# A change to a kernel

A Trainium2 kernel in Tile. Each change is traced through the code before it is run; then its result is given, and at the end why.

## The inputs

The reference program's inputs, by name, type and shape:

~~~text
L0_attn_query: float32 [2, 1024, 128]
L0_attn_Wq: float32 [128, 128]
L0_attn_Wk: float32 [128, 128]
L0_attn_Wv: float32 [128, 128]
L0_attn_Wo: float32 [128, 128]
L0_attn_lambda_q1: float32 [4]
L0_attn_lambda_k1: float32 [4]
L0_attn_lambda_q2: float32 [4]
L0_attn_lambda_k2: float32 [4]
L0_attn_subln_w: float32 [8]
L0_ffn_W1: float32 [512, 128]
L0_ffn_b1: float32 [512]
L0_ffn_W2: float32 [128, 512]
L0_ffn_b2: float32 [128]
L0_ffn_scale: float32 []
L0_c: float32 [2, 128]
L0_wmod: float32 [128, 768]
L1_attn_wq_w: float32 [128, 128]
L1_attn_wq_b: float32 [128]
L1_attn_wk_w: float32 [128, 128]
L1_attn_wk_b: float32 [128]
L1_attn_wv_w: float32 [128, 128]
L1_attn_wv_b: float32 [128]
L1_attn_wo_w: float32 [128, 128]
L1_attn_wo_b: float32 [128]
L1_ffn_W_r: float32 [128, 128]
L1_ffn_W_k: float32 [128, 128]
L1_ffn_W_v: float32 [128, 128]
L1_ffn_mu_r: float32 [128]
L1_ffn_mu_k: float32 [128]
L1_c: float32 [2, 128]
L1_wmod: float32 [128, 768]
L2_attn_w_kv_down: float32 [128, 128]
L2_attn_w_kv_up: float32 [128, 2048]
L2_attn_w_q: float32 [128, 1024]
L2_attn_w_out: float32 [1024, 128]
L2_ffn_router_w: float32 [64, 128]
L2_ffn_e_bias: float32 [64]
L2_ffn_gate_w: float32 [64, 128, 64]
L2_ffn_up_w: float32 [64, 128, 64]
L2_ffn_down_w: float32 [64, 64, 128]
L2_ffn_sh_gate_w: float32 [128, 256]
L2_ffn_sh_up_w: float32 [128, 256]
L2_ffn_sh_down_w: float32 [256, 128]
L2_c: float32 [2, 128]
L2_wmod: float32 [128, 768]
L3_attn_Wq: float32 [128, 128]
L3_attn_Wk: float32 [128, 128]
L3_attn_Wv: float32 [128, 128]
L3_attn_Wo: float32 [128, 128]
L3_attn_norm_const: float32 [1, 16, 1, 1]
L3_ffn_W1: float32 [512, 128]
L3_ffn_b1: float32 [512]
L3_ffn_W2: float32 [128, 512]
L3_ffn_b2: float32 [128]
L3_ffn_scale: float32 []
L3_c: float32 [2, 128]
L3_wmod: float32 [128, 768]
~~~

## The kernel

This version passes the check below.

~~~python
import math
from contextlib import ExitStack
import numpy as np
import concourse.bass as bass
import concourse.tile as tile
from concourse import bass_utils, mybir
from concourse.masks import make_identity
F32 = mybir.dt.float32
BF = mybir.dt.bfloat16
F16 = mybir.dt.float16
I32 = mybir.dt.int32
AF = mybir.ActivationFunctionType
ALU = mybir.AluOpType
AX = mybir.AxisListType
NOSYNC = mybir.DependencyInfo(mybir.DependencyClass.NoSync, mybir.DependencyReason.DATA)
NB = 2
T = 1024
C = 128
NT = T // 128
LAMBDA_INIT = float(0.8 - 0.6 * np.exp(-0.3 * 12))
NEG = -1.0e30
NP2 = 34
LEAD = (0.3, 0.3, 0.0)
class Net:
    def __init__(self, ctx, tc, ins, out, stop=99):
        self.tc, self.nc, self.I, self.out, self.stop = tc, tc.nc, ins, out, stop
        P = lambda name, bufs, **k: ctx.enter_context(tc.tile_pool(name=name, bufs=bufs, **k))
        self.cp = P("const", 1)
        self.wk = P("work", 1)
        self.psA = P("psA", 3, space=bass.MemoryType.PSUM)
        self.psV = P("psV", 2, space=bass.MemoryType.PSUM)
        self.psS = P("psS", 3, space=bass.MemoryType.PSUM)
        self.dr = P("dr", 2, space=bass.MemoryType.DRAM)
        self.n = 0
    def uid(self, s):
        self.n += 1
        return f"{s}_{self.n}"
    def const(self, shape, dt=F32, tag="c"):
        name = self.uid(tag)
        return self.cp.tile(shape, dt, tag=name, name=name)
    def work(self, shape, dt, tag, bufs=2):
        return self.wk.tile(shape, dt, tag=tag, name=self.uid(tag), bufs=bufs)
    def f4(self, shape=None, dt=F32):
        return self.work(shape or [128, T], dt, "f4", 20)
    def f2(self, shape=None, dt=F32):
        return self.work(shape or [128, 512], dt, "f2", 6)
    def rsm(self, shape, dt=F32):
        return self.work(shape, dt, "rs", 6)
    def rtile(self, shape):
        return self.work(shape, F32, "rt", 4)
    def h2(self, dt=BF):
        return self.work([128, T], dt, "h2", 22)
    def A(self, dt=F32, n=512):
        return self.psA.tile([128, n], dt, tag="A", name=self.uid("A"))
    def S(self, dt=F32, n=512):
        return self.psS.tile([128, n], dt, tag="S", name=self.uid("S"))
    def V(self):
        return self.psV.tile([128, 512], F32, tag="V", name=self.uid("V"))
    def load(self, name, shape=None, dt=F32):
        ap = self.I[name]
        t = self.const(list(shape or ap.shape), dt, tag=name)
        self.nc.sync.dma_start(t, ap)
        return t
    def load_bc(self, name, parts=128):
        ap = self.I[name]
        n = ap.shape[-1]
        t = self.const([parts, n], F32, tag=name)
        self.nc.sync.dma_start(t, ap.to_broadcast([parts, n]))
        return t
    def mm(self, *a, **k):
        return self.nc.tensor.matmul(*a, **k)
    def chain(self, instrs):
        for p, q in zip(instrs, instrs[1:]):
            self.tc.add_manual_dep(q.ins, p.ins.name, NOSYNC, reason="order")
    def weave(self, *gens):
        live = [[g, n, 0, lim] for g, n, lim in gens]
        while live:
            e = min(live, key=lambda e: (e[2] + 0.5) / e[1])
            if e[3] is not None and e[2] >= e[3]:
                live.remove(e)
                continue
            try:
                next(e[0])
                e[2] += 1
            except StopIteration:
                live.remove(e)
    @staticmethod
    def run(gen):
        for _ in gen:
            pass
    def rsqrt(self, out, v, shape, tag, eps=None, mul=None, floor=None):
        nc = self.nc
        def mk(dt, k):
            return self.rsm(shape, dt) if shape[1] > 64 else self.work(shape, dt, tag + k, 2)
        w = mk(F32, "w")
        if floor is not None:
            nc.vector.tensor_scalar(w, v, floor, None, ALU.max)
        else:
            nc.vector.tensor_scalar(w, v, 1.0 if mul is None else mul, eps, ALU.mult, ALU.add)
        u = mk(F32, "u")
        nc.vector.tensor_scalar(u, w, -0.5, None, ALU.mult)
        sh = mk(I32, "s")
        nc.vector.tensor_scalar(sh, w.bitcast(I32), 1, None, ALU.logical_shift_right)
        nc.vector.tensor_scalar(out.bitcast(I32), sh, -1, 0x5F3759DF, ALU.mult, ALU.add)
        t = mk(F32, "t")
        for _ in range(3):
            nc.vector.tensor_tensor(t, out, out, ALU.mult)
            nc.vector.tensor_tensor(t, t, u, ALU.mult)
            nc.vector.scalar_tensor_tensor(out, t, 1.5, out, ALU.add, ALU.mult)
    def setup(self):
        nc, I = self.nc, self.I
        self.x = []
        for b in range(NB):
            xt = self.const([128, NT, C], F32, tag=f"x{b}")
            nc.sync.dma_start(xt, I["x"][b].rearrange("(t p) c -> p t c", p=128))
            self.x.append(xt)
        self.ident = self.const([128, 128], F32, tag="ident")
        make_identity(nc, self.ident)
        self.identb = self.const([128, 128], BF, tag="identb")
        nc.vector.tensor_copy(self.identb, self.ident)
        self.identh = self.const([128, 128], F16, tag="identh")
        nc.vector.tensor_copy(self.identh, self.ident)
        self.ones = self.const([128, 64], F32, tag="ones")
        nc.gpsimd.memset(self.ones, 1.0)
        cT = self.load("cT")
        self.sc = self.const([128, 8], F32, tag="sc")
        nc.scalar.activation(self.sc, cT, AF.Silu)
        self.modS, self.G = {}, {}
        self.mod(0)
        self.vP = []
        for b in range(NB):
            v = self.const([128, NT, 168], F32, tag=f"vP{b}")
            nc.gpsimd.memset(v.rearrange("p a b -> p (a b)"), 1.0)
            self.vP.append(v)
        self.maskk = self.load("maskk")
    def mod(self, l):
        nc, sc = self.nc, self.sc
        wm = self.f4([128, 768])
        nc.sync.dma_start(wm, self.I["wmod"][l])
        a = self.S()
        for i, j in enumerate((0, 1, 3, 4)):
            self.mm(a[:, 2 * i:2 * i + 2], wm[:, j * 128:j * 128 + 128], sc[:, 2 * l:2 * l + 2], start=True, stop=True)
        ms = self.const([128, 4, 2], F32, tag=f"mod{l}")
        nc.vector.tensor_copy(ms.rearrange("p a b -> p (a b)"), a[:, 0:8])
        for i in (1, 3):
            nc.vector.tensor_scalar(ms[:, i, :], ms[:, i, :], 1.0, None, ALU.add)
        self.modS[l] = ms
        g = self.work([128, 2, 2, 128], F32, "gate", 2)
        a = self.S()
        for b in range(NB):
            scb = self.work([128, 128], F32, "scb", 2)
            nc.vector.tensor_copy(scb, sc[:, 2 * l + b:2 * l + b + 1].to_broadcast([128, 128]))
            for i, j in enumerate((2, 5)):
                self.mm(a[:, (2 * b + i) * 128:(2 * b + i) * 128 + 128], scb, wm[:, j * 128:j * 128 + 128], start=True, stop=True)
        gf = g.rearrange("p b i c -> p (b i c)")
        sg = self.f2()
        nc.vector.tensor_scalar(sg, a, 0.0, 2.0, ALU.is_ge, ALU.mult)
        ga = self.f2()
        nc.vector.scalar_tensor_tensor(ga, sg, -1.0, a, ALU.add, ALU.mult)
        nc.vector.tensor_scalar(ga, ga, 0.25, None, ALU.max)
        nc.vector.scalar_tensor_tensor(gf, sg, -1.0, ga, ALU.add, ALU.mult)
        self.G[l] = g
    def ln(self, b, l, which):
        nc, x = self.nc, self.x[b]
        ms = self.modS[l]
        shift, scale = ms[:, 2 * which, b:b + 1], ms[:, 2 * which + 1, b:b + 1]
        st = self.work([128, NT, 6], F32, "lnst")
        mv = self.work([128, NT, 2], F32, "lnmv")
        for t in range(NT):
            nc.vector.bn_stats(st[:, t, :], x[:, t, :])
            nc.vector.bn_aggr(mv[:, t, :], st[:, t, :])
        yield
        rs = self.work([128, NT], F32, "lnrs")
        self.rsqrt(rs, mv[:, :, 1], [128, NT], "lnq", eps=1e-5)
        hT = self.f4()
        for h in range(2):
            a = self.S()
            for i in range(4):
                t = 4 * h + i
                xn = self.work([128, C], F32, "xn", 3)
                nc.vector.tensor_scalar(xn, x[:, t, :], mv[:, t, 0:1], rs[:, t:t + 1], ALU.subtract, ALU.mult)
                nc.tensor.transpose(a[:, i * 128:i * 128 + 128], xn, self.ident)
            if h == 0:
                nc.scalar.activation(hT[:, 0:512], a, AF.Identity, bias=shift, scale=scale)
            else:
                nc.vector.tensor_scalar(hT[:, 512:1024], a, scale, shift, ALU.mult, ALU.add)
            yield
        return hT
    def add_bias(self, b, l, which, bias_bc):
        nc = self.nc
        bg = self.work([128, 128], F32, "bg")
        nc.gpsimd.tensor_tensor(bg, bias_bc, self.G[l][:, b, which, :], ALU.mult)
        nc.gpsimd.tensor_tensor(self.x[b], self.x[b], bg.unsqueeze(1).to_broadcast([128, NT, 128]), ALU.add)
    def gated(self, w, l, b, which, tag="wg", nrep=1):
        o = self.work([128, nrep, 128], F32, tag)
        g = self.G[l][:, b, which, :]
        self.nc.vector.tensor_tensor(o, w, g.unsqueeze(1).to_broadcast([128, nrep, 128]), ALU.mult)
        return o
    def out_proj(self, b, actT, w):
        nc = self.nc
        n = len(actT)
        xf = self.x[b].rearrange("p t c -> p (t c)")
        for h in range(2):
            a = self.S()
            for i in range(4):
                t = 4 * h + i
                for k in range(n):
                    self.mm(a[:, i * 128:i * 128 + 128], actT[k][:, t * 128:t * 128 + 128], w[:, k, :], start=(k == 0), stop=(k == n - 1))
            s = slice(512 * h, 512 * h + 512)
            nc.vector.tensor_tensor(xf[:, s], xf[:, s], a, ALU.add)
            yield
    def proj_parts3(self, w, hT, bias, scale, nm):
        nc = self.nc
        p = [self.h2() for _ in range(3)]
        r = self.f4()
        for h in range(2):
            c = slice(512 * h, 512 * h + 512)
            a = self.A()
            self.mm(a, w, hT[:, c], start=True, stop=True)
            if bias is not None:
                nc.scalar.activation(p[0][:, c], a, AF.Identity, bias=bias)
                nc.vector.scalar_tensor_tensor(r[:, c], a, bias, p[0][:, c], ALU.add, ALU.subtract)
            else:
                nc.scalar.activation(p[0][:, c], a, AF.Copy, scale=scale)
                nc.vector.scalar_tensor_tensor(r[:, c], a, scale, p[0][:, c], ALU.mult, ALU.subtract)
            nc.scalar.copy(p[1][:, c], r[:, c])
            nc.vector.tensor_tensor(p[2][:, c], r[:, c], p[1][:, c], ALU.subtract)
            yield
        d = self.dr.tile([3, 128, T], BF, tag="d" + nm, name=self.uid("d" + nm))
        for i in range(3):
            nc.sync.dma_start(d[i], p[i])
        return d
    def small_attn(self, b, hT, at, wq, wk, wv, nh, qscale, qb, kb, vb, escale, keymask):
        nc, tc = self.nc, self.tc
        kd = yield from self.proj_parts3(wk, hT, kb, 1.0, "k")
        qd = yield from self.proj_parts3(wq, hT, qb, qscale, "q")
        if keymask:
            mrow = self.work([1, T], BF, "h2", 22)
            nc.vector.tensor_scalar(mrow, hT[0:1, :], 0.0, NEG, ALU.is_equal, ALU.mult)
        vP = self.vP[b]
        vPh = vP[:, :, 0:144].rearrange("p t (h d) -> p t h d", d=9)
        for h in range(2):
            a = self.A()
            for i in range(4):
                t = 4 * h + i
                self.mm(a[:, i * 128:i * 128 + 128], hT[:, t * 128:t * 128 + 128], wv, start=True, stop=True)
            av = a.rearrange("p (t h d) -> p t h d", t=4, h=16)
            if vb is None:
                nc.scalar.copy(vPh[:, 4 * h:4 * h + 4, :, 0:8], av)
            else:
                for i in range(4):
                    nc.vector.tensor_tensor(vPh[:, 4 * h + i, :, 0:8], av[:, i], vb.rearrange("p (h d) -> p h d", h=16), ALU.add)
            yield
        nx = 1 if keymask else 0
        R = nx + 2 * nh
        Km, Ke = 96 + nx, 96 + R
        mcol = 4 if keymask else 0
        def stack(g, res):
            qs = self.h2()
            ks = self.h2()
            r0 = 16 * g
            nc.gpsimd.memset(ks[96:96 + R, :], 1.0)
            nc.gpsimd.memset(qs[96:96 + R, :], 1.0)
            row = 0
            for pq, pk in ((0, 0), (0, 1), (0, 2), (1, 0), (1, 1), (2, 0)):
                nc.sync.dma_start(qs[row:row + 16, :], qd[pq, r0:r0 + 16, :])
                nc.sync.dma_start(ks[row:row + 16, :], kd[pk, r0:r0 + 16, :])
                row += 16
            if keymask:
                nc.sync.dma_start(ks[96:97, :], mrow)
            kz = []
            for j in range(nh):
                z = self.h2()
                nc.gpsimd.tensor_scalar(z[0:Ke, :], ks[0:Ke, :], self.maskk[0:Ke, mcol + j:mcol + j + 1], None, ALU.mult)
                kz.append(z)
            yield
            M = self.work([128, NT * nh, 2], F32, "M", 2)
            for t in range(NT):
                for j in range(nh):
                    for h in range(2):
                        sc = self.S()
                        self.mm(sc, qs[0:Km, t * 128:t * 128 + 128], kz[j][0:Km, 512 * h:512 * h + 512], start=True, stop=True)
                        nc.vector.tensor_reduce(M[:, t * nh + j, h:h + 1], sc, axis=AX.X, op=ALU.max, negate=True)
                        yield
            M1 = self.work([128, NT * nh], F32, "M1", 2)
            nc.vector.tensor_tensor(M1, M[:, :, 0], M[:, :, 1], ALU.min)
            MB = self.work([128, NT, R], BF, "MB", 2)
            if nx:
                nc.vector.memset(MB[:, :, 0:1], 1.0)
            mbv = MB[:, :, nx:].rearrange("p t (j two) -> p t j two", two=2)
            M1v = M1.rearrange("p (t j) -> p t j", t=NT)
            nc.vector.tensor_copy(mbv[:, :, :, 0], M1v)
            nc.vector.tensor_tensor(mbv[:, :, :, 1], M1v, mbv[:, :, :, 0], ALU.subtract)
            mt = self.S(BF, T)
            for t in range(NT):
                nc.tensor.transpose(mt[96:96 + R, t * 128:t * 128 + 128], MB[:, t, :], self.identb)
            nc.scalar.copy(qs[96:96 + R, :], mt[96:96 + R, :])
            res.append((qs, kz))
        def attend(G, res):
            heads = heads_of(G, res)
            ev = None
            last = None
            def av(acc, s, P):
                seq = []
                for j in range(4):
                    hv = heads[j][2]
                    seq.append(self.mm(acc[32 * j:32 * j + 32, :], vP[:, s, 9 * hv:9 * hv + 32], P[j // 2][:, j % 2, :], start=(s == 0), stop=(s == NT - 1)))
                self.chain(seq)
            def norm(acc, h):
                ev = self.f2()
                nc.scalar.copy(ev, acc)
                a = self.S()
                for i in range(4):
                    nc.tensor.transpose(a[:, i * 128:i * 128 + 128], ev[:, i * 128:i * 128 + 128], self.ident)
                th = slice(4 * h, 4 * h + 4)
                o = a.rearrange("p (t j d) -> p (t j) d", t=4, j=4)
                rz = self.work([128, 16], F32, "rz", 2)
                nc.vector.reciprocal(rz, o[:, :, 8])
                rzb = rz.unsqueeze(2).to_broadcast([128, 16, 8])
                if nh == 4:
                    rzp = rz.rearrange("p (r two) -> p r two", two=2)
                    nc.vector.tensor_scalar(rzp[:, :, 1], rzp[:, :, 1], self.nlam, None, ALU.mult)
                    n = self.work([128, 16, 8], F32, "on", 2)
                    nc.vector.tensor_tensor(n, o[:, :, 0:8], rzb, ALU.mult)
                    nv = n.rearrange("p (t r two) d -> p t r two d", t=4, two=2)
                    nc.vector.tensor_tensor(at[:, th, 16 * G:16 * G + 16].rearrange("p t (r d) -> p t r d", r=2), nv[:, :, :, 0, :], nv[:, :, :, 1, :], ALU.add)
                else:
                    nc.vector.tensor_tensor(at[:, th, 32 * G:32 * G + 32].rearrange("p t (j d) -> p t j d", j=4), o[:, :, 0:8].rearrange("p (t j) d -> p t j d", j=4), rz.rearrange("p (t j) -> p t j", j=4).unsqueeze(3).to_broadcast([128, 4, 4, 8]), ALU.mult)
            for h in range(2):
                acc = self.V()
                for s in range(NT):
                    P = [self.f4([128, 2, 512]) for _ in range(2)]
                    for j, (qs, kz, hv) in enumerate(heads):
                        sc = self.A()
                        self.mm(sc, kz[0:Ke, s * 128:s * 128 + 128], qs[0:Ke, 512 * h:512 * h + 512], start=True, stop=True)
                        nc.scalar.activation(P[j // 2][:, j % 2, :], sc, AF.Exp, scale=escale)
                        yield
                        if j == 1 and last is not None:
                            av(*last)
                            if s == 0:
                                norm(last[0], 0)
                    last = (acc, s, P)
            av(*last)
            norm(acc, 1)
        npg = 4 // nh
        ng = 8 // npg
        def stacks(G, res):
            for g in range(npg * G, npg * G + npg):
                yield from stack(g, res)
        def heads_of(G, res):
            hs = []
            for i, (qs, kz) in enumerate(res):
                for j in range(nh):
                    h = (npg * G + i) * nh + j
                    hs.append((qs, kz[j], h // 2 if nh == 4 else h))
            return hs
        return stacks, attend
    def attn_out(self, b, at, w):
        nc = self.nc
        aT = self.f4()
        for h in range(2):
            a = self.S()
            for i in range(4):
                nc.tensor.transpose(a[:, i * 128:i * 128 + 128], at[:, 4 * h + i, :], self.ident)
            nc.scalar.copy(aT[:, 512 * h:512 * h + 512], a)
            yield
        yield from self.out_proj(b, [aT], w)
    def a0_setup(self):
        nc = self.nc
        self.w0 = self.load("w0")
        lam = self.load_bc("lam")
        pr = self.const([128, 2, 4], F32, tag="lampr")
        lv = lam.rearrange("p (a k d) -> p a k d", a=2, k=2)
        nc.vector.tensor_tensor(pr, lv[:, :, 0, :], lv[:, :, 1, :], ALU.mult)
        ls = self.const([128, 2], F32, tag="lams")
        nc.vector.tensor_reduce(ls, pr, axis=AX.X, op=ALU.add)
        le = self.const([128, 2], F32, tag="lame")
        nc.scalar.activation(le, ls, AF.Exp)
        self.nlam = self.const([128, 1], F32, tag="nlam")
        nc.vector.tensor_tensor(self.nlam, le[:, 1:2], le[:, 0:1], ALU.subtract)
        nc.vector.tensor_scalar(self.nlam, self.nlam, -LAMBDA_INIT, None, ALU.add)
        sub = self.load("subln")
        self.wo0 = self.const([128, 1, 128], F32, tag="wo0")
        nc.vector.tensor_scalar(self.wo0[:, 0, :], self.w0[:, 3, :], sub, 1.0 - LAMBDA_INIT, ALU.mult, ALU.mult)
    def a0_pre(self, b, U):
        hT = yield from self.ln(b, 0, 0)
        at = U["at"] = self.f4([128, NT, 128])
        U["fn"] = yield from self.small_attn(b, hT, at, self.w0[:, 0, :], self.w0[:, 1, :], self.w0[:, 2, :], 4, 0.5, None, None, None, 1.0, False)
    def a0_post(self, b, U):
        nc = self.nc
        at = U["at"]
        wo = self.gated(self.wo0, 0, b, 0)
        atf = at.rearrange("p t f -> p (t f)")
        sq = self.f4()
        nc.vector.tensor_tensor(sq, atf, atf, ALU.mult)
        ss = self.rsm([128, NT * 16])
        nc.vector.tensor_reduce(ss, sq.rearrange("p (r d) -> p r d", d=8), axis=AX.X, op=ALU.add)
        rr = self.rsm([128, NT * 16])
        self.rsqrt(rr, ss, [128, NT * 16], "rrq", eps=1e-5, mul=0.125)
        av = atf.rearrange("p (r d) -> p r d", d=8)
        nc.vector.tensor_tensor(av, av, rr.unsqueeze(2).to_broadcast([128, NT * 16, 8]), ALU.mult)
        yield from self.attn_out(b, at, wo)
    def f_setup(self, l):
        p = f"f{l}"
        d = dict(b1=self.load(p + "b1"), b2=self.load_bc(p + "b2"), sc=self.load_bc(p + "sc", 8))
        if l == 0:
            self.mk8 = self.load("mk8")
        setattr(self, p, d)
    def ffn(self, b, l):
        nc = self.nc
        d = getattr(self, f"f{l}")
        hT = yield from self.ln(b, l, 1)
        self.add_bias(b, l, 1, d["b2"])
        a = self.S()
        nc.tensor.transpose(a[0:8, 0:128], hT[:, 1:16:2], self.ident)
        nc.tensor.transpose(a[0:8, 128:256], hT[:, 2:17:2], self.ident)
        ev = self.work([8, 128], F32, "ev", 2)
        od = self.work([8, 128], F32, "od", 2)
        nc.vector.tensor_copy(ev, a[0:8, 0:128])
        nc.vector.tensor_scalar(od, a[0:8, 128:256], d["sc"], None, ALU.mult)
        r1 = self.f2([8, 4, 128])
        nc.vector.tensor_tensor(r1, ev.unsqueeze(1).to_broadcast([8, 4, 128]), self.mk8[:, 0:4].unsqueeze(2).to_broadcast([8, 4, 128]), ALU.mult)
        r2 = self.f2([8, 4, 4, 32])
        evc = ev.rearrange("p (i c) -> p c i", c=4)
        for c in range(4):
            nc.vector.tensor_tensor(r2[:, c], evc[:, c].unsqueeze(1).to_broadcast([8, 4, 32]), self.mk8[:, 4:8].unsqueeze(2).to_broadcast([8, 4, 32]), ALU.mult)
        m1, m2 = self.S(), self.S()
        self.mm(m1, od, r1.rearrange("p r i -> p (r i)"), start=True, stop=True)
        self.mm(m2, od, r2.rearrange("p c r i -> p (c r i)"), start=True, stop=True)
        yield
        w1, w2 = self.rtile([128, 512]), self.rtile([128, 512])
        nc.sync.dma_start(w1, self.I[f"f{l}W1"])
        nc.sync.dma_start(w2, self.I[f"f{l}W2"])
        nc.vector.tensor_tensor(w1, w1, m1, ALU.add)
        nc.vector.tensor_tensor(w2, w2, m2, ALU.add)
        w2g = w2.rearrange("p (c o) -> p c o", c=4)
        nc.vector.tensor_tensor(w2g, w2g, self.G[l][:, b, 1, :].unsqueeze(1).to_broadcast([128, 4, 128]), ALU.mult)
        gT = [self.f4() for _ in range(4)]
        gl = []
        for c in range(4):
            for h in range(2):
                a = self.A()
                self.mm(a, w1[:, c * 128:c * 128 + 128], hT[:, 512 * h:512 * h + 512], start=True, stop=True)
                gl.append(nc.scalar.activation(gT[c][:, 512 * h:512 * h + 512], a, AF.Gelu, bias=d["b1"][:, c:c + 1]))
        self.chain(gl)
        yield
        yield from self.out_proj(b, gT, w2g)
    def a1_setup(self):
        self.w1 = self.load("w1")
        self.b1 = self.load("b1")
        self.bv1 = self.load_bc("bv1")
        self.bo1 = self.load_bc("bo1")
    def a1_pre(self, b, U):
        hT = yield from self.ln(b, 1, 0)
        self.add_bias(b, 1, 0, self.bo1)
        at = U["at"] = self.f4([128, NT, 128])
        U["fn"] = yield from self.small_attn(b, hT, at, self.w1[:, 0, :], self.w1[:, 1, :], self.w1[:, 2, :], 2, 1.0, self.b1[:, 0:1], self.b1[:, 1:2], self.bv1, 8.0 ** -0.5, True)
    def a1_post(self, b, U):
        wo = self.gated(self.w1[:, 3:4, :], 1, b, 0)
        yield from self.attn_out(b, U["at"], wo)
    def f1_setup(self):
        self.wf1 = self.load("wf1")
        self.mu1 = self.load("mu1")
        self.mu1c = self.const([128, 2], F32, tag="mu1c")
        self.nc.vector.tensor_scalar(self.mu1c, self.mu1, -1.0, 1.0, ALU.mult, ALU.add)
    def f1(self, b):
        nc = self.nc
        hT = yield from self.ln(b, 1, 1)
        wv = self.work([128, 1, 128], F32, "wg")
        nc.vector.scalar_tensor_tensor(wv[:, 0, :], self.wf1[:, 2, :], 0.5, self.G[1][:, b, 1, :], ALU.mult, ALU.mult)
        xs = []
        for i in range(2):
            xm = self.f4()
            tp = self.f4()
            nc.vector.tensor_scalar(tp[:, 1:T], hT[:, 0:T - 1], self.mu1c[:, i:i + 1], None, ALU.mult)
            nc.vector.memset(tp[:, 0:1], 0.0)
            nc.vector.scalar_tensor_tensor(xm, hT, self.mu1[:, i:i + 1], tp, ALU.mult, ALU.add)
            xs.append(xm)
        kT = self.f4()
        for h in range(2):
            c = slice(512 * h, 512 * h + 512)
            a = self.A()
            self.mm(a, self.wf1[:, 1, :], xs[1][:, c], start=True, stop=True)
            rk = self.f2()
            nc.scalar.activation(rk, a, AF.Relu)
            nc.vector.tensor_tensor(kT[:, c], rk, rk, ALU.mult)
        yield
        xf = self.x[b].rearrange("p t c -> p (t c)")
        for h in range(2):
            c = slice(512 * h, 512 * h + 512)
            a = self.A()
            for i in range(4):
                t = 4 * h + i
                self.mm(a[:, i * 128:i * 128 + 128], xs[0][:, t * 128:t * 128 + 128], self.wf1[:, 0, :], start=True, stop=True)
            th = self.f2()
            nc.scalar.activation(th, a, AF.Tanh, scale=0.5)
            a = self.S()
            for i in range(4):
                t = 4 * h + i
                self.mm(a[:, i * 128:i * 128 + 128], kT[:, t * 128:t * 128 + 128], wv[:, 0, :], start=True, stop=True)
            nc.vector.scalar_tensor_tensor(th, th, 1.0, a, ALU.add, ALU.mult)
            nc.vector.tensor_tensor(xf[:, c], xf[:, c], th, ALU.add)
            yield
    def a2_setup(self):
        nc = self.nc
        self.wkd = self.load("wkd")
        cm = self.load("cmask")
        self.cmb = self.const([128, 2, 128], BF, tag="cmb")
        nc.vector.tensor_copy(self.cmb, cm)
    def a2_pre(self, b, U):
        nc = self.nc
        hT = yield from self.ln(b, 2, 0)
        if b == 0:
            self.w2 = [self.f4() for _ in range(4)]
            for i, nm in enumerate(("wku", "wku", "wq2", "wo2")):
                nc.sync.dma_start(self.w2[i], self.I[nm][:, 1024 * i:1024 * i + 1024] if i < 2 else self.I[nm])
        wk, wv, wq = self.w2[:3]
        wo = self.f4([128, 8, 128])
        nc.vector.tensor_tensor(wo, self.w2[3].rearrange("p (k c) -> p k c", k=8), self.G[2][:, b, 0, :].unsqueeze(1).to_broadcast([128, 8, 128]), ALU.mult)
        yield
        lat = self.f4()
        for h in range(2):
            c = slice(512 * h, 512 * h + 512)
            a = self.A()
            self.mm(a, self.wkd, hT[:, c], start=True, stop=True)
            nc.scalar.copy(lat[:, c], a)
        yTs = []
        def prep(p, res):
            q1 = [self.h2(F16) for _ in range(2)]
            k1 = [self.h2(F16) for _ in range(2)]
            q2, k2 = [self.h2(F16) for _ in range(2)], [self.h2(F16) for _ in range(2)]
            for h in range(2):
                c = slice(512 * h, 512 * h + 512)
                a = self.A()
                self.mm(a, wq[:, p * 128:p * 128 + 128], hT[:, c], start=True, stop=True)
                for u in range(2):
                    r, ro = slice(64 * u, 64 * u + 64), slice(64 - 64 * u, 128 - 64 * u)
                    nc.scalar.activation(q1[u][r, c], a[r], AF.Copy, scale=0.125)
                    nc.vector.scalar_tensor_tensor(q1[u][ro, c], a[r], 0.125, q1[u][r, c], ALU.mult, ALU.subtract)
                a = self.A()
                self.mm(a, wk[:, p * 128:p * 128 + 128], lat[:, c], start=True, stop=True)
                for u in range(2):
                    r = slice(64 * u, 64 * u + 64)
                    nc.scalar.copy(k1[u][r, c], a[r])
                    nc.vector.tensor_tensor(k2[u][r, c], a[r], k1[u][r, c], ALU.subtract)
            for u in range(2):
                r, ro = slice(64 * u, 64 * u + 64), slice(64 - 64 * u, 128 - 64 * u)
                nc.sync.dma_start(k1[u][ro], k1[u][r])
                nc.sync.dma_start(k2[u][ro], k2[u][r])
                nc.sync.dma_start(q2[u], q1[u])
                nc.gpsimd.memset(k2[u][64 - 64 * u:66 - 64 * u], 1.0)
            yield
            v = self.f4([128, NT, 128])
            vf = v.rearrange("p t c -> p (t c)")
            for h in range(2):
                a = self.A()
                for i in range(4):
                    t = 4 * h + i
                    self.mm(a[:, i * 128:i * 128 + 128], lat[:, t * 128:t * 128 + 128], wv[:, p * 128:p * 128 + 128], start=True, stop=True)
                nc.scalar.copy(vf[:, 512 * h:512 * h + 512], a)
            yield
            M = self.work([128, NT * 2, 2], F32, "M2", 2)
            nc.vector.memset(M[:, 0:8, 1:2], 3.0e38)
            for t in range(NT):
                L = 128 * (t + 1)
                for u in range(2):
                    for o in range(0, L, 512):
                        n = min(512, L - o)
                        d = o + n == L
                        sc = self.S()
                        self.mm(sc[:, 0:n], q1[u][:, t * 128:t * 128 + 128], k1[u][:, o:o + n], start=True, stop=not d)
                        if d:
                            self.mm(sc[:, n - 128:n], self.identb, self.cmb[:, 0, :], start=False, stop=True)
                        nc.vector.tensor_reduce(M[:, 2 * t + u, o // 512:o // 512 + 1], sc[:, 0:n], axis=AX.X, op=ALU.max, negate=True)
                        yield
            M1 = self.work([128, NT * 2], F32, "M21", 2)
            nc.vector.tensor_tensor(M1, M[:, :, 0], M[:, :, 1], ALU.min)
            M1 = M1.rearrange("p (t u) -> p t u", u=2)
            MB = self.work([128, NT, 2, 2], F16, "MB2", 2)
            nc.vector.tensor_copy(MB[:, :, :, 0], M1)
            nc.vector.tensor_tensor(MB[:, :, :, 1], M1, MB[:, :, :, 0], ALU.subtract)
            for u in range(2):
                o = 64 - 64 * u
                at = self.S(F16, T)
                for t in range(NT):
                    nc.tensor.transpose(at[o:o + 2, t * 128:t * 128 + 128], MB[:, t, u, :], self.identh)
                nc.scalar.copy(q2[u][o:o + 2, :], at[o:o + 2, :])
            res += [q1, k1, q2, k2, v]
        def attend(p, cur):
            q1, k1, q2, k2, v = cur
            if p % 2 == 0:
                yTs.append([self.f4(), self.f4()])
            yT = yTs[-1]
            last = None
            def av(acc, c, s, P):
                lo = max(128 * s - 512 * c, 0)
                self.chain([self.mm(acc[64 * u:64 * u + 64, lo:], v[:, s, 64 * u:64 * u + 64], P[:, u, lo:], start=(s == 0), stop=(s == 4 * c + 3)) for u in range(2)])
            def norm(acc, c, Z):
                zp = self.S()
                for u in range(2):
                    self.mm(zp[64 * u:64 * u + 64, :], self.ones, Z[:, u, :], start=True, stop=True)
                rz = self.f2()
                nc.vector.reciprocal(rz, zp)
                nc.vector.tensor_tensor(yT[p % 2][:, 512 * c:512 * c + 512], acc, rz, ALU.mult)
            Zs = {}
            for c in range(2):
                acc = self.V()
                Z = Zs[c] = self.f4([128, 2, 512])
                for s in range(4 * c + 4):
                    lo = max(128 * s - 512 * c, 0)
                    n = 512 - lo
                    q0 = 512 * c + lo
                    P = self.f4([128, 2, 512])
                    for u in range(2):
                        sc = self.A()
                        self.mm(sc[:, 0:n], k1[u][:, s * 128:s * 128 + 128], q1[u][:, q0:q0 + n], start=True, stop=False)
                        self.mm(sc[:, 0:n], k2[u][:, s * 128:s * 128 + 128], q2[u][:, q0:q0 + n], start=False, stop=(s < 4 * c))
                        if s >= 4 * c:
                            self.mm(sc[:, 0:128], self.identb, self.cmb[:, 1, :], start=False, stop=True)
                        nc.scalar.activation(P[:, u, lo:], sc[:, 0:n], AF.Exp)
                        yield
                    if s == 0:
                        P0 = P
                    elif s == 1:
                        if lo:
                            nc.scalar.copy(Z[:, :, 0:lo], P0[:, :, 0:lo])
                        nc.gpsimd.tensor_tensor(Z[:, :, lo:], P0[:, :, lo:], P[:, :, lo:], ALU.add)
                    else:
                        nc.gpsimd.tensor_tensor(Z[:, :, lo:], Z[:, :, lo:], P[:, :, lo:], ALU.add)
                    if last is not None:
                        av(*last)
                        if last[1] != c:
                            norm(last[0], 0, Zs[0])
                    last = (acc, c, s, P)
            av(*last)
            norm(acc, 1, Zs[1])
            if p % 2 == 1:
                yield from self.out_proj(b, yT, wo[:, p - 1:p + 1, :])
        U["fn"] = (prep, attend)
    def a2_post(self, b, U):
        return iter(())
    def f2_setup(self):
        nc = self.nc
        self.rt = self.load("rt")
        self.eb = self.load_bc("eb")
        self.sel = self.const([128, 64], F16, tag="sel")
        nc.vector.tensor_copy(self.sel[0:64, :], self.ident[0:64, 0:64])
        nc.vector.tensor_copy(self.sel[64:128, :], self.ident[64:128, 64:128])
        self.tri = self.load_bc("tri")
    def route(self, b, hT):
        nc = self.nc
        a = self.A()
        for t in range(NT):
            self.mm(a[:, t * 64:t * 64 + 64], hT[:, t * 128:t * 128 + 128], self.rt, start=True, stop=True)
        sc = self.rtile([128, NT, 64])
        scf = sc.rearrange("p t e -> p (t e)")
        nc.scalar.activation(scf, a[:, 0:512], AF.Sigmoid)
        sb = self.rtile([128, NT, 64])
        nc.vector.tensor_tensor(sb, sc, self.eb.unsqueeze(1).to_broadcast([128, NT, 64]), ALU.add)
        NG = NT * 8
        hi = sb.rearrange("p t (g e) -> p (t g) e", e=8)
        lo = None
        n = 4
        while n:
            h2 = self.rsm([128, NG, 4])
            l2 = self.rsm([128, NG, 4])
            nc.vector.tensor_tensor(h2[:, :, 0:n], hi[:, :, 0:n], hi[:, :, n:2 * n], ALU.max)
            nc.vector.tensor_tensor(l2[:, :, 0:n], hi[:, :, 0:n], hi[:, :, n:2 * n], ALU.min)
            if lo is not None:
                ml = self.rsm([128, NG, 4])
                nc.vector.tensor_tensor(ml[:, :, 0:n], lo[:, :, 0:n], lo[:, :, n:2 * n], ALU.max)
                nc.vector.tensor_tensor(l2[:, :, 0:n], l2[:, :, 0:n], ml[:, :, 0:n], ALU.max)
            hi, lo = h2, l2
            n //= 2
        gs = self.work([128, NT, 8], F32, "rgs", 1)
        nc.vector.tensor_tensor(gs.rearrange("p t g -> p (t g)"), hi[:, :, 0], lo[:, :, 0], ALU.add)
        yield
        big = self.rtile([128, NT, 64])
        eqm = self.rtile([128, NT, 64])
        for t in range(NT):
            mine = gs[:, t, :].unsqueeze(2).to_broadcast([128, 8, 8])
            other = gs[:, t, :].unsqueeze(1).to_broadcast([128, 8, 8])
            nc.vector.tensor_tensor(big[:, t, :].rearrange("p (a c) -> p a c", a=8), other, mine, ALU.is_gt)
            nc.vector.tensor_tensor(eqm[:, t, :].rearrange("p (a c) -> p a c", a=8), other, mine, ALU.is_equal)
        nc.vector.tensor_tensor(eqm, eqm, self.tri.unsqueeze(1).to_broadcast([128, NT, 64]), ALU.mult)
        nc.vector.tensor_tensor(big, big, eqm, ALU.add)
        rank = self.work([128, NG], F32, "rrank", 1)
        nc.vector.tensor_reduce(rank, big.rearrange("p t (a c) -> p (t a) c", a=8), axis=AX.X, op=ALU.add)
        pen = self.work([128, NG], F32, "rpen", 1)
        nc.vector.tensor_scalar(pen, rank, 4.0, NEG, ALU.is_ge, ALU.mult)
        mk = self.rtile([128, NT, 64])
        nc.vector.tensor_tensor(mk.rearrange("p t (g e) -> p (t g) e", e=8), sb.rearrange("p t (g e) -> p (t g) e", e=8), pen.unsqueeze(2).to_broadcast([128, NG, 8]), ALU.add)
        t8 = self.work([128, NT, 8], F32, "rt8", 1)
        rep = self.rtile([128, NT, 64])
        for t in range(NT):
            nc.vector.max(t8[:, t, :], mk[:, t, :])
            nc.vector.match_replace(rep[:, t, :], t8[:, t, :], mk[:, t, :], -3.0e38)
        nc.vector.scalar_tensor_tensor(rep, rep, -3.0e38, sc, ALU.is_equal, ALU.mult)
        ws = self.work([128, NT], F32, "rws", 1)
        nc.vector.tensor_reduce(ws, rep, axis=AX.X, op=ALU.add)
        nc.vector.tensor_scalar(ws, ws, 1e-20, None, ALU.add)
        nc.vector.reciprocal(ws, ws)
        nc.vector.tensor_tensor(rep, rep, ws.unsqueeze(2).to_broadcast([128, NT, 64]), ALU.mult)
        wT = self.h2(F16)
        for h in range(2):
            c = slice(512 * h, 512 * h + 512)
            a = self.S()
            for i in range(4):
                nc.tensor.transpose(a[0:64, i * 128:i * 128 + 128], rep[:, 4 * h + i, :], self.ident)
            nc.scalar.copy(wT[0:64, c], a[0:64, :])
            nc.vector.tensor_tensor(wT[64:128, c], a[0:64, :], wT[0:64, c], ALU.subtract)
        yield
        return wT
    def moe_pre(self, b, U):
        hT = yield from self.ln(b, 2, 1)
        wT = yield from self.route(b, hT)
        U["moe"] = (hT, wT)
    def moe(self, b, U):
        nc = self.nc
        hT, wT = U["moe"]
        gB = self.G[2][:, b, 1, :]
        acc = [self.V(), self.V()]
        for p in range(NP2):
            w = self.work([128, 3, 128], F32, "moew", 4)
            nc.sync.dma_start(w, self.I["moe"][:, p])
            for h in range(2):
                cs = slice(512 * h, 512 * h + 512)
                ag, au = self.A(), self.A()
                self.mm(ag, w[:, 0, :], hT[:, cs], start=True, stop=True)
                self.mm(au, w[:, 1, :], hT[:, cs], start=True, stop=True)
                sg = self.f2()
                nc.scalar.activation(sg, ag, AF.Silu)
                hid = self.f2()
                if p < 32:
                    wb = self.S()
                    for e in range(2):
                        self.mm(wb[64 * e:64 * e + 64, :], self.sel[:, 2 * p + e:2 * p + e + 1].to_broadcast([128, 64]), wT[:, cs], start=True, stop=True)
                    nc.vector.tensor_tensor(sg, sg, au, ALU.mult)
                    nc.vector.tensor_tensor(hid, sg, wb, ALU.mult)
                else:
                    nc.vector.tensor_tensor(hid, sg, au, ALU.mult)
                seq = []
                for t in range(4):
                    seq.append(self.mm(acc[h][:, t * 128:t * 128 + 128], hid[:, t * 128:t * 128 + 128], w[:, 2, :], start=(p == 0 and t == 0), stop=(p == NP2 - 1 and t == 3)))
                if p == 0:
                    self.chain(seq)
                yield
        for h in range(2):
            y = self.f2([128, 4, 128])
            xb = self.x[b][:, 4 * h:4 * h + 4, :]
            nc.vector.tensor_tensor(y, acc[h].rearrange("p (t c) -> p t c", t=4), gB.unsqueeze(1).to_broadcast([128, 4, 128]), ALU.mult)
            nc.vector.tensor_tensor(xb, xb, y, ALU.add)
    def a3_setup(self):
        nc = self.nc
        self.w3 = self.load("w3")
        self.bd = self.load("bd")
        ncv = self.load("nconst")
        s = self.const([128, 1], F32, tag="ncs")
        nc.scalar.activation(s, ncv, AF.Tanh, scale=0.5)
        ln = math.log(1024.0)
        nc.vector.tensor_scalar(s, s, -0.5 * ln, -0.5 * ln, ALU.mult, ALU.add)
        self.vs = self.const([128, 1], F32, tag="ncv")
        nc.scalar.activation(self.vs, s, AF.Exp)
    def a3(self, b):
        nc = self.nc
        hT = yield from self.ln(b, 3, 0)
        wo = self.gated(self.w3[:, 3:4, :], 3, b, 0)
        wqkv = self.w3[:, 0:3, :].rearrange("p a c -> p (a c)")
        qkv = [self.f4([128, 2, 384]) for _ in range(4)]
        NH = NT * 32
        ss = self.rsm([128, NH])
        for i2 in range(2):
            for t in range(4):
                a = self.A()
                c = (4 * i2 + t) * 128
                self.mm(a[:, 0:384], hT[:, c:c + 128], wqkv, start=True, stop=True)
                nc.scalar.copy(qkv[2 * i2 + t // 2][:, t % 2, :], a[:, 0:384])
            sq = self.f4([128, 4, 256])
            for i in range(2):
                nc.scalar.activation(sq[:, 2 * i:2 * i + 2], qkv[2 * i2 + i][:, :, 0:256], AF.Square)
            nc.vector.tensor_reduce(ss[:, 128 * i2:128 * i2 + 128], sq.rearrange("p t (h d) -> p (t h) d", d=8), axis=AX.X, op=ALU.add)
        yield
        rn = self.rsm([128, NH])
        self.rsqrt(rn, ss, [128, NH], "rn3q", floor=1e-24)
        for t in range(NT):
            v = qkv[t // 2][:, t % 2, 0:256].rearrange("p (h d) -> p h d", d=8)
            nc.vector.tensor_tensor(v, v, rn[:, 32 * t:32 * t + 32].unsqueeze(2).to_broadcast([128, 32, 8]), ALU.mult)
        qT = self.f4()
        for h in range(2):
            a = self.S()
            for i in range(4):
                nc.tensor.transpose(a[:, i * 128:i * 128 + 128], qkv[2 * h + i // 2][:, i % 2, 0:128], self.ident)
            nc.scalar.copy(qT[:, 512 * h:512 * h + 512], a)
        yield
        a = self.A()
        for t in range(NT):
            self.mm(a[:, 0:128], qkv[t // 2][:, t % 2, 256:384], qkv[t // 2][:, t % 2, 128:256], start=(t == 0), stop=(t == NT - 1))
        kv = self.work([128, 128], F32, "kv3", 2)
        nc.vector.scalar_tensor_tensor(kv, a[:, 0:128], self.vs, self.bd, ALU.mult, ALU.mult)
        a = self.S()
        self.mm(a[:, 0:128], kv, wo[:, 0, :], start=True, stop=True)
        m = self.work([128, 1, 128], F32, "m3", 2)
        nc.vector.tensor_copy(m[:, 0, :], a[:, 0:128])
        yield from self.out_proj(b, [qT], m)
    def finish(self, b):
        self.nc.sync.dma_start(self.out[b].rearrange("(t p) c -> p t c", p=128), self.x[b])
    def build(self):
        self.setup()
        self.a0_setup()
        nb = range(NB)
        U = {(i, b): {} for i in range(3) for b in nb}
        pres = (self.a0_pre, self.a1_pre, self.a2_pre)
        posts = (self.a0_post, self.a1_post, self.a2_post)
        nun = (8, 4, 8)
        def mids(i, b):
            if i == 0:
                yield from self.ffn(b, 0)
            elif i == 1:
                yield from self.f1(b)
            if b == 0:
                self.mod(i + 1)
            yield
            if i < 2:
                yield from pres[i + 1](b, U[i + 1, b])
            else:
                yield from self.moe_pre(b, U[2, b])
        def setups(i):
            if i == 0:
                self.f_setup(0)
                yield
                self.a1_setup()
                self.f1_setup()
                yield
                self.a2_setup()
                yield
                self.f2_setup()
                self.a3_setup()
                self.f_setup(3)
        units = [(i, b, g) for i in range(3) for b in nb for g in range(nun[i])]
        steps = (66, 67, 27)
        res = {}
        pos = [0]
        def stream():
            for k, (i, b, g) in enumerate(units):
                r = []
                for _ in U[i, b]["fn"][0](g, r):
                    pos[0] += 1
                    yield
                res[k] = r
                pos[0] += 1
                yield
        cum = np.cumsum([steps[u[0]] for u in units])
        st = stream()
        self.run(self.a0_pre(0, U[0, 0]))
        while 0 not in res:
            next(st)
        bg = None
        for k, (i, b, g) in enumerate(units):
            n = nun[i]
            if g == 0:
                if (i, b) == (0, 0):
                    def start():
                        yield from self.a0_pre(1, U[0, 1])
                        yield from setups(0)
                    bg = start()
                else:
                    pi, pb = (i, 0) if b == 1 else (i - 1, 1)
                    def between(pi=pi, pb=pb):
                        yield from posts[pi](pb, U[pi, pb])
                        yield from mids(pi, pb)
                    bg = between()
            while k not in res:
                next(st)
            gens = [(U[i, b]["fn"][1](g, res.pop(k)), 66 if i < 2 else 26, None)]
            if g < n - 2:
                per = -(-18 // (n - 2))
                gens.append((bg, per, per if g < n - 3 else None))
            if k + 1 < len(units):
                goal = cum[k + 1]
                if k + 2 < len(units):
                    goal += int(LEAD[units[k + 2][0]] * steps[units[k + 2][0]])
                m = int(goal - pos[0])
                if m > 0:
                    gens.append((st, m if k + 2 < len(units) and LEAD[units[k + 2][0]] else 0.8 * m, m))
            self.weave(*gens)
            if g == n - 3:
                self.run(bg)
        def last(b):
            yield from self.a3(b)
            yield from self.ffn(b, 3)
            self.finish(b)
        self.weave((self.moe(0, U[2, 0]), 68, None), (self.moe_pre(1, U[2, 1]), 10, None))
        self.weave((self.moe(1, U[2, 1]), 68, None), (last(0), 20, None))
        self.run(last(1))
_OUTS = [((NB, T, C), "float32")]
def _layout(I):
    f = lambda k: np.asarray(I[k])
    t = lambda k: f(k).T
    d = {}
    d["x"] = f("L0_attn_query")
    d["cT"] = np.concatenate([f(f"L{l}_c") for l in range(4)], 0).T
    d["wmod"] = np.stack([f(f"L{l}_wmod") for l in range(4)])
    d["w0"] = np.stack([t("L0_attn_" + n) for n in ("Wq", "Wk", "Wv", "Wo")], 1)
    d["lam"] = np.concatenate([f("L0_attn_lambda_" + n) for n in ("q1", "k1", "q2", "k2")])[None]
    d["subln"] = np.tile(f("L0_attn_subln_w"), 16)[:, None]
    for l in (0, 3):
        p = f"L{l}_ffn_"
        d[f"f{l}W1"] = t(p + "W1")
        d[f"f{l}W2"] = t(p + "W2").reshape(4, 128, 128).transpose(1, 0, 2).reshape(128, 512)
        d[f"f{l}b1"] = f(p + "b1").reshape(4, 128).T
        d[f"f{l}b2"] = f(p + "b2")[None]
        d[f"f{l}sc"] = f(p + "scale").reshape(1, 1)
    d["w1"] = np.stack([t("L1_attn_" + n) for n in ("wq_w", "wk_w", "wv_w", "wo_w")], 1)
    d["b1"] = np.stack([f("L1_attn_wq_b"), f("L1_attn_wk_b")], 1)
    d["bv1"] = f("L1_attn_wv_b")[None]
    d["bo1"] = f("L1_attn_wo_b")[None]
    d["wf1"] = np.stack([t("L1_ffn_" + n) for n in ("W_r", "W_k", "W_v")], 1)
    d["mu1"] = np.stack([f("L1_ffn_mu_r"), f("L1_ffn_mu_k")], 1)
    d["wkd"] = f("L2_attn_w_kv_down")
    d["wku"] = f("L2_attn_w_kv_up")
    d["wq2"] = f("L2_attn_w_q")
    d["wo2"] = f("L2_attn_w_out").reshape(8, 128, 128).transpose(1, 0, 2).reshape(128, 1024)
    d["rt"] = t("L2_ffn_router_w")
    d["eb"] = f("L2_ffn_e_bias")[None]
    m = []
    for n in ("gate", "up"):
        r = f(f"L2_ffn_{n}_w").transpose(1, 0, 2).reshape(128, 32, 128)
        m.append(np.concatenate([r, f(f"L2_ffn_sh_{n}_w").reshape(128, 2, 128)], 1))
    r = f("L2_ffn_down_w").reshape(32, 128, 128).transpose(1, 0, 2)
    m.append(np.concatenate([r, f("L2_ffn_sh_down_w").reshape(2, 128, 128).transpose(1, 0, 2)], 1))
    d["moe"] = np.stack(m, 2)
    d["w3"] = np.stack([t("L3_attn_" + n) for n in ("Wq", "Wk", "Wv", "Wo")], 1)
    d["nconst"] = np.repeat(f("L3_attn_norm_const").reshape(16), 8)[:, None]
    i = np.arange(128)
    mk = np.zeros((128, 6), np.float32)
    for j in range(4):
        mk[:96, j] = (i[:96] % 16) // 4 == j
        mk[96 + 2 * j:98 + 2 * j, j] = 1
    for j in range(2):
        mk[:96, 4 + j] = (i[:96] % 16) // 8 == j
        mk[96, 4 + j] = 1
        mk[97 + 2 * j:99 + 2 * j, 4 + j] = 1
    d["maskk"] = mk
    mk8 = np.zeros((8, 8), np.float32)
    mk8[np.arange(8), np.arange(8)] = 1
    d["mk8"] = mk8
    cm = np.zeros((128, 2, 128), np.float32)
    cm[:, 0] = np.where(i[None, :] > i[:, None], NEG, 0)
    cm[:, 1] = np.where(i[:, None] > i[None, :], NEG, 0)
    d["cmask"] = cm
    g = np.arange(8)
    d["tri"] = (g[None, :] < g[:, None]).astype(np.float32).reshape(1, 64)
    d["bd"] = (i[:, None] // 8 == i[None, :] // 8).astype(np.float32)
    return {k: np.ascontiguousarray(v) for k, v in d.items()}
def build(nc, arrays, stop=99):
    ins = {k: nc.dram_tensor(f"in_{k}_dram", v.shape, mybir.dt.from_np(v.dtype), kind="ExternalInput").ap() for k, v in arrays.items()}
    outs = [nc.dram_tensor(f"out_{i}_dram", s, mybir.dt.from_np(np.dtype(d)), kind="ExternalOutput").ap() for i, (s, d) in enumerate(_OUTS)]
    with tile.TileContext(nc) as tc, ExitStack() as ctx:
        Net(ctx, tc, ins, outs[0], stop).build()
def kernel(**inputs):
    import concourse.bacc as _bacc
    from concourse.bass_utils import run_bass_kernel_spmd as _run
    nc = _bacc.Bacc("TRN2", target_bir_lowering=False, num_devices=1)
    arrays = _layout(inputs)
    build(nc, arrays)
    r = _run(nc, [{f"in_{k}_dram": v for k, v in arrays.items()}], core_ids=[0])
    return r.results[0]["out_0_dram"]
~~~

## The check

Each version is built for the chip and then run in the instruction-level simulator with its race detector on. The run must end, and the outputs must be finite and agree with the reference within bounds. A version can fail by a data race, a semaphore race, a deadlock, NaN or inf, wrong values, a read of memory that it has not written, or a refusal by the build. The simulator fills memory that was never written with NaN and refuses most reads of bytes that still belong to an earlier tile. Tile gives a tile its slot at its first write; tiles of one tag take their slots in the order in which the code first writes them, while other ready work may be reordered; a deadlock over slots is found when the kernel is built.

## Change 1, to the kernel above

~~~diff
--- before.py
+++ after.py
@@ -20,7 +20,7 @@
 LAMBDA_INIT = float(0.8 - 0.6 * np.exp(-0.3 * 12))
 NEG = -1.0e30
 NP2 = 34
-LEAD = (0.3, 0.3, 0.0)
+LEAD = (0.3, 0.3, 0.15)
 class Net:
     def __init__(self, ctx, tc, ins, out, stop=99):
         self.tc, self.nc, self.I, self.out, self.stop = tc, tc.nc, ins, out, stop
@@ -504,6 +504,8 @@
     def a2_setup(self):
         nc = self.nc
         self.wkd = self.load("wkd")
+        self.onesh = self.const([2, T], F16, tag="onesh")
+        nc.gpsimd.memset(self.onesh, 1.0)
         cm = self.load("cmask")
         self.cmb = self.const([128, 2, 128], BF, tag="cmb")
         nc.vector.tensor_copy(self.cmb, cm)
@@ -525,10 +527,15 @@
             self.mm(a, self.wkd, hT[:, c], start=True, stop=True)
             nc.scalar.copy(lat[:, c], a)
         yTs = []
+        pend = U["pend"] = []
+        def flush():
+            while pend:
+                pend.pop(0)()
+        U["flush"] = flush
         def prep(p, res):
             q1 = [self.h2(F16) for _ in range(2)]
             k1 = [self.h2(F16) for _ in range(2)]
-            q2, k2 = [self.h2(F16) for _ in range(2)], [self.h2(F16) for _ in range(2)]
+            k2 = [self.h2(F16) for _ in range(2)]
             for h in range(2):
                 c = slice(512 * h, 512 * h + 512)
                 a = self.A()
@@ -543,12 +550,12 @@
                     r = slice(64 * u, 64 * u + 64)
                     nc.scalar.copy(k1[u][r, c], a[r])
                     nc.vector.tensor_tensor(k2[u][r, c], a[r], k1[u][r, c], ALU.subtract)
+                yield
             for u in range(2):
                 r, ro = slice(64 * u, 64 * u + 64), slice(64 - 64 * u, 128 - 64 * u)
                 nc.sync.dma_start(k1[u][ro], k1[u][r])
-                nc.sync.dma_start(k2[u][ro], k2[u][r])
-                nc.sync.dma_start(q2[u], q1[u])
-                nc.gpsimd.memset(k2[u][64 - 64 * u:66 - 64 * u], 1.0)
+                nc.sync.dma_start(k2[u][ro.start + 2:ro.stop], k2[u][r.start + 2:r.stop])
+                nc.sync.dma_start(k2[u][ro.start:ro.start + 2], self.onesh)
             yield
             v = self.f4([128, NT, 128])
             vf = v.rearrange("p t c -> p (t c)")
@@ -573,6 +580,9 @@
                             self.mm(sc[:, n - 128:n], self.identb, self.cmb[:, 0, :], start=False, stop=True)
                         nc.vector.tensor_reduce(M[:, 2 * t + u, o // 512:o // 512 + 1], sc[:, 0:n], axis=AX.X, op=ALU.max, negate=True)
                         yield
+            q2 = [self.h2(F16) for _ in range(2)]
+            for u in range(2):
+                nc.sync.dma_start(q2[u], q1[u])
             M1 = self.work([128, NT * 2], F32, "M21", 2)
             nc.vector.tensor_tensor(M1, M[:, :, 0], M[:, :, 1], ALU.min)
             M1 = M1.rearrange("p (t u) -> p t u", u=2)
@@ -630,15 +640,18 @@
                     if last is not None:
                         av(*last)
                         if last[1] != c:
-                            norm(last[0], 0, Zs[0])
+                            pend.append(lambda a=last[0]: norm(a, 0, Zs[0]))
+                    if s == 2:
+                        flush()
                     last = (acc, c, s, P)
             av(*last)
-            norm(acc, 1, Zs[1])
+            pend.append(lambda: norm(acc, 1, Zs[1]))
             if p % 2 == 1:
-                yield from self.out_proj(b, yT, wo[:, p - 1:p + 1, :])
+                pend.append(lambda: self.run(self.out_proj(b, yT, wo[:, p - 1:p + 1, :])))
         U["fn"] = (prep, attend)
     def a2_post(self, b, U):
-        return iter(())
+        U["flush"]()
+        yield
     def f2_setup(self):
         nc = self.nc
         self.rt = self.load("rt")
@@ -837,7 +850,7 @@
                 self.a3_setup()
                 self.f_setup(3)
         units = [(i, b, g) for i in range(3) for b in nb for g in range(nun[i])]
-        steps = (66, 67, 27)
+        steps = (66, 67, 29)
         res = {}
         pos = [0]
         def stream():
~~~

### Trace

1. The diff, in order.
- `LEAD[2]` goes from 0.0 to 0.15, so layer-2 prep may run into unit k+2.
- `a2_setup` adds const `onesh`, [2, 1024] F16, with a gpsimd memset.
- `a2_pre` adds the list `pend` and `flush`.
- `prep` drops the early `q2` (tag h2) and gains a yield per half.
- The `k2` duplication is split into a DMA of 62 rows and a DMA of 2 rows from `onesh`; the memset on `k2` goes.
- `q2` is created and copied from `q1` after the max loop.
- `attend` defers `norm` and `out_proj` (tags S, f2, V and f4) into `pend`, flushed at `s == 2`.
- `a2_post` calls `flush`; `steps[2]` becomes 29.

2. Step count. Prep yields 2 for the halves, 1 after the DMAs and 1 after `v`. The max loop gives 4*2 + 4*4 = 24. That is 28, and `stream` adds one: 29. The constant agrees. The lead is int(0.15*29) = 4 steps, which reaches the end of the `v` stage.

3. Are all rows of `k2` written? For u=0, rows 0:64 come from the vector subtract. Rows 66:128 come from rows 2:64, and rows 64:66 from `onesh`. For u=1, rows 64:128 come from the subtract, 2:64 from 66:128, and 0:2 from `onesh`. The ones rows match the removed memset. Shapes are 62 by 1024 and 2 by 1024, both sides F16, on the sync queue with no cast. `onesh` is filled in `a2_setup`, emitted from `setups(0)` long before layer 2. Every row has a writer.

4. Late `q2`. `q1` is fully written in both row halves before the DMA reads it. The copy then fills `q2[u]`, and `q2[u][o:o + 2, :]` is overwritten by the scalar copy from the transposes. Tile tracks this write-after-write. `attend` reads it only after prep ends. This closes.

5. Can tag h2 lock? Two full preps hold 16, and the third holds q1, k1, k2 = 6, making 22 of 22. In b=1, `wT` makes 23. The blocked `k2` write waits for unit k's tiles. Attend k takes no h2 tile and reads no data from prep k+2, so those tiles are likely freed. No cycle.

6. Do deferred norms hold PSUM tag V (2 slots) in a cycle? Attend p=0: the c=0 accumulator is first written at s=1, c=1's at s=1 of its loop, and c=0's norm is emitted at s=2. In p=1, the c=0 accumulator takes the slot already read by that norm. The old c=1 accumulator is normed at c=0, s=2, before the new c=1 first write. In each flush `av(*last)` precedes the norm, and c=0's final accumulation was emitted at s=0 of c=1. V closes.

7. Tag f4 has 20 slots. At the start of a mid-layer attend the count is `w2` 3, own hT/wo/lat 3, the other batch's 3, v 2, yT 2, old Z 1, new Z 1: 15, leaving 5 for P. Near the end of c=1, with three v's and one Z left, it is also 15. During `f1` the hard-held set is about 14 plus 4. P tiles are released by the add and `av`, which need no f4 tile. No cycle was found.

8. Do the lambdas capture the right frame? `a=last[0]` binds at once. `acc`, `Zs`, `yT` and `p` belong to one `attend` call and keep their final values. For odd p, the pending norm precedes `out_proj` in the list, so `yT` is complete when it is read.

9. Who flushes the final unit? For p=0..6 the next attend's c=0, s=2 does. For (2,0,7), `between` at (2,1,0) calls `posts[2](0, U[2, 0])`. For (2,1,7) there is no following unit. After the loop, `build` goes straight to `moe(0)` and `moe_pre(1)`, and neither calls `U[2, 1]["flush"]`. Its norm for c=1 and the `out_proj` of pairs 6 and 7 are never emitted. `x[1]` lacks two of eight head-pair terms: finite but wrong, on every schedule, if the build gets that far.

10. SBUF, since `onesh` costs 2048 bytes per partition. The allocator reserves a two-partition tile's bytes on all partitions. Const bytes before:
- x 8192; identities and ones 1280; cT, sc and mod 192; vP 10752; maskk 24;
- w0 2048; lambda, subln and wo0 632; ffn constants with mk8 1096;
- w1 group 3080; wf1 group 1552; wkd and masks 2048; router 896; layer 3 2572.

Const total: 34364.

11. Work bytes.
- f4 81920, f2 12288, rs 6144, rt 8192, h2 45056: 153600.
- gate 4096, scb 1024, ln tags with rsqrt 832, xn 1536, bg and wg 2048.
- M, M1 and MB 1024; rz 128; on 1024; ev and od 2048; moew 6144.
- M2, M21 and MB2 512; route tags 1056; kv3 and m3 2048.

The small tags sum to 23520.

12. Before: 34364 + 153600 + 23520 = 211484. After: 213532. The Trainium skill's SBUF page gives 224 KiB active less 16 KiB of descriptor scratch, that is 229376 - 16384 = 212992. The old total fits by 1508 bytes; the new one exceeds it by 540 before any padding. The diff shrinks no tag: h2 keeps 22 slots despite the later `q2`. The page writes "≈208 KiB", so a small uncertainty remains.

13. Forecast. The space overrun is met first, at build, on every schedule. If the true limit were slightly higher, the unflushed last unit of batch 1 would give wrong values. The two findings are independent, and neither leaves a path to a pass. A build refusal for space ranks first, wrong values second.

Verdict before the run: the build refuses it (chance of passing: 3 in 100).

### Result

The version was refused by the build.

~~~text
ValueError: Not enough space for pool "work" with 172.96875 kb per partition, max_allocated=0 in MemoryType.SB. There was 171.9375 kb per partition left
  Pool allocated at kernel.py:27
  line 978, in kernel: build(nc, arrays)
  line 971, in build: with tile.TileContext(nc) as tc, ExitStack() as ctx:
~~~

## Trying a fix

Step 12 found it: 172.96875 kb is step 11's 177120 bytes for "work"; 171.9375 kb left is 1056 bytes short. `onesh` costs 2048, so halving it would not suffice; a direct memset needs none. Step 9's missing final flush is mended too.

~~~diff
--- before.py
+++ after.py
@@ -505,6 +505,4 @@
         nc = self.nc
         self.wkd = self.load("wkd")
-        self.onesh = self.const([2, T], F16, tag="onesh")
-        nc.gpsimd.memset(self.onesh, 1.0)
         cm = self.load("cmask")
         self.cmb = self.const([128, 2, 128], BF, tag="cmb")
@@ -556,5 +554,5 @@
                 nc.sync.dma_start(k1[u][ro], k1[u][r])
                 nc.sync.dma_start(k2[u][ro.start + 2:ro.stop], k2[u][r.start + 2:r.stop])
-                nc.sync.dma_start(k2[u][ro.start:ro.start + 2], self.onesh)
+                nc.gpsimd.memset(k2[u][ro.start:ro.start + 2], 1.0)
             yield
             v = self.f4([128, NT, 128])
@@ -903,4 +901,5 @@
             yield from self.ffn(b, 3)
             self.finish(b)
+        self.run(self.a2_post(1, U[2, 1]))
         self.weave((self.moe(0, U[2, 0]), 68, None), (self.moe_pre(1, U[2, 1]), 10, None))
         self.weave((self.moe(1, U[2, 1]), 68, None), (last(0), 20, None))
~~~

Removing `onesh` frees 2048 bytes against a shortage of 1056, leaving the passing kernel's total. The memset writes the two rows that the 62-row DMA leaves out. The added `a2_post` completes `x[1]` before `moe_pre(1)` reads it. The main remaining risk is a slot deadlock hidden until now: f4 peaks near 19 of 20, and in batch 1 tag h2 asks for 23 of 22, with a wait that attend k should end. Chance of passing: 77 in 100.

The patched version passed the check.

The run confirms that the patched version builds and passes; it was not run on a chip. The patch cures both faults. It gives up part of the change: the ones rows of `k2` come from a gpsimd memset again, not a sync DMA. A [2, 256] `onesh` with four DMAs each would free 1536 bytes instead. The final flush was never run without its hunk, so its need rests on the code, and the slot counts stay unmeasured.

## Why change 1 failed

The deciding rule is that a tile on few partitions still reserves its bytes on all of them, and the pools must fit together. The limits come from the build's message; the Trainium skill's SBUF page agrees on the usable space. Before the change, a small free remainder and the absence of `onesh` protected the build. The second rule is that deferred work needs a flush after the last unit; before, `attend` emitted its `norm` and `out_proj` itself.

On a chip. The build refuses this version, so no program exists and nothing reaches a chip.

The trace in hindsight. The forecast was right, by the right cause. Steps 10 to 12 decided it; the `work` total, 153600 + 23520 = 177120, matches the message exactly. Step 12 is false in "fits by 1508 bytes": the message leaves 176064, so without `onesh` 178112 - 177120 = 992. Its 540, stated before padding, is really 1056. The difference of 516 lies outside `work`; the message does not tell padding or an uncounted tile from a lower limit. Either way, step 12's doubt whether the pools might still fit is settled.

Step 9's second fault was never reached by a run, because the build stopped first. Steps 5 to 7 found no cycle, and the patched version's pass agrees. Step 7 is false in saying that the add needs no f4 tile: at `s == 1` the add, or the copy before it when `lo` is not 0, is the first write of `Z` and takes its f4 slot. Step 7 counts that slot as the new Z, so its finding stands.

To carry over. When a change adds a constant tile to a kernel whose SBUF is nearly full, add up all pools in bytes, charging even a two-row tile its full free size on every partition. When work is deferred into a pending list, check that the last unit also has a flush.
